# A change to a kernel

A Trainium2 kernel in raw Bass. Each change is traced through the code before it is run; then its result is given, and at the end why.

## The inputs

The reference program's inputs, by name, type and shape:

~~~text
L0_attn_x: float32 [32, 256, 128]
L0_attn_Wq: float32 [128, 128]
L0_attn_bq: float32 [128]
L0_attn_Wk: float32 [128, 128]
L0_attn_bk: float32 [128]
L0_attn_Wv: float32 [128, 128]
L0_attn_bv: float32 [128]
L0_attn_Wo: float32 [128, 128]
L0_attn_bo: float32 [128]
L0_attn_prior_lambda: float32 []
L0_ffn_gate_w: float32 [12, 128]
L0_ffn_expert_bias: float32 [12]
L0_ffn_w1: float32 [8, 256, 128]
L0_ffn_w2: float32 [8, 128, 256]
~~~

## The kernel

This version passes the check below. Parts that the changes do not touch are left out, as marked.

~~~python
from contextlib import ExitStack
import concourse.bass as bass
from concourse import mybir
F32 = mybir.dt.float32
F32R = mybir.dt.float32r
BF16 = mybir.dt.bfloat16
I32 = mybir.dt.int32
ALU = mybir.AluOpType
ACT = mybir.ActivationFunctionType
AX = mybir.AxisListType
P = 128
def wait(eng, sem, value):
    if not (isinstance(value, int) and value <= 0):
        eng.wait_ge(sem, value)
# ... lines 15 to 21 left out
def build(nc, x, wq, bq, wk, bk, wv, bv, wo, bo, lam, gate, ebias, w1, w2, ident, tri, prior, out, reach):
# ... lines 23 to 30 left out
    KT = L // P
# ... lines 32 to 34 left out
    SEG = ((0, 8), (8, 8), (16, 16), (32, 16), (48, 16), (0, 16), (16, 16), (32, 16), (48, 8), (56, 8))
    NSEG = len(SEG)
    HALF = 5
    TS = max(n for _, n in SEG)
    GS = 256
    groups = [(2 * n * P + FE * (GS - 1)) // GS for _, n in SEG]
    NG = max(groups)
    SLOTS = NG * GS
    FAR = float(8 * SLOTS)
    MAGIC = float(2 ** 23)
    WE = 1024
    RX, RY = 6, 4
    reach += reach % 2
    WIDE = 32 + 2 * reach
    assert reach <= L // 2 - 32
    def through(counts):
        total = [0]
        for c in counts:
            total.append(total[-1] + c)
        return total
    G0 = through(groups)
# ... lines 56 to 65 stand in the diff
        return sum(32 * SEG[i][1] for i in range(q % 2, q + 1, 2))
    assert D == P and FE * 256 == w1.shape[1] and KT == 2 and G * J == H and E == 12 and FE == 8
    sizes = sorted(set(groups))
    xg_all = {(n, i): nc.dram_tensor(f"xg{n}_{i}", (n * GS, 2 * D), BF16).ap() for n in sizes for i in range(2)}
    yg_all = {(n, i): nc.dram_tensor(f"yg{n}_{i}", (n * GS + 16, D), F32).ap() for n in sizes for i in range(2)}
    kq_kept = nc.dram_tensor("kq_kept", (P, 4, L), BF16).ap()
    xg = [xg_all[n, q % 2] for q, n in enumerate(groups)]
    yg = [yg_all[n, q % 2] for q, n in enumerate(groups)]
    with ExitStack() as ctx:
        def sb(name, shape, dt=F32):
            return ctx.enter_context(nc.sbuf_tensor(name, shape, dt))
        def sem(name):
            return ctx.enter_context(nc.semaphore(name))
        x_all = sb("x_all", [P, TILES * D])
# ... lines 80 to 97 left out
        meanvar = sb("meanvar", [P, TS, 2])
# ... lines 99 to 120 left out
        z_gain = sb("z_gain", [P, TS])
        z_scale = sb("z_scale", [P, 2, TS])
        z_bias = sb("z_bias", [P, 2, TS])
# ... lines 124 to 139 left out
        x_cols = sb("x_cols", [P, RX, 2, GS], BF16)
# ... lines 141 to 182 left out
        o_lo = sb("o_lo", [P, L], BF16)
        bo_parts = sb("bo_parts", [P, D], BF16)
        three_rows = sb("three_rows", [P, P], BF16)
        banks = ctx.enter_context(nc.psum_tensor("banks", [P, 8, 512], F32))
        x_in = [sem(f"x_in{s}") for s in range(HALF)]
        consts_in, w1_in, w2_in, gate_in, attn_in = (
            sem("consts_in"), sem("w1_in"), sem("w2_in"), sem("gate_in"), sem("attn_in"))
        zero_in = {k: sem(f"zero_in{k[0]}_{k[1]}") for k in xg_all}
        out_stored = sem("out_stored")
        pool_set, dve_set, pool_split, ffn_ready, tri_ready, attn_ready, attn_pool_ready = (
            sem("pool_set"), sem("dve_set"), sem("pool_split"), sem("ffn_ready"), sem("tri_ready"), sem("attn_ready"),
            sem("attn_pool_ready"))
        waits_met = sem("waits_met")
# ... lines 196 to 202 stand in the diff
        cols_in = [sem(f"cols_in{i}") for i in range(RX)]
        y_out = [sem(f"y_out{i}") for i in range(RY)]
        gathered = [sem(f"gathered{t}") for t in range(TS)]
        kq_in = [sem(f"kq_in{i}") for i in range(2)]
        kq_out = sem("kq_out")
        combined = sem("combined")
        A = {n: sem(f"a_{n}") for n in (
            "stats_done var_ready rstd_ready rstd_step norm_step xn_ready xn_turned xt_hi_ready xt_ready "
            "kq_done kq_hi_ready kq_ready v_done v_ready "
            "raw_done max_done max_step cols_ready cols_turned shift_ready "
            "st_done exp_done pv_done ot_ready ot_turned rden_step o_ready "
            "on_turned o_hi_ready o_ready2 proj_done x_added").split()}
        def tile_cols(t, n=1):
            return x_all[:, bass.ds(t * D, n * D)]
        block = ctx.enter_context(nc.Block())
        @block.sync
        def _(sp):
            x_tiles = x.rearrange("(n p) d -> p n d", p=P)
            xv = x_all[:].rearrange("p (n d) -> p n d", d=D)
            def load_x(q):
                t0, nt = SEG[q]
# ... lines 224 to 250 left out
            def load_cols(q, g):
# ... lines 252 to 254 left out
                wait(sp, C["up_done"], n + 1 - RX)
                sp.dma_start_transpose(x_cols[:, n % RX], xg[q][g * GS:(g + 1) * GS, :]).then_inc(cols_in[n % RX], 16)
            def store_y(q, g):
                n = G0[q] + g
                if g == 0 and q >= 2:
                    used = max((i for i in range(q) if groups[i] == groups[q] and i % 2 == q % 2), default=-1)
                    wait(sp, combined, T0[used + 1])
                wait(sp, C["y_ready"], n + 1)
                rows = yg[q][g * GS:(g + 1) * GS, :]
                sp.dma_start(rows.rearrange("(j p) d -> p j d", p=P), y_rows[:, n % RY]).then_inc(y_out[n % RY], 16)
            def store_out(q):
                t0, nt = SEG[q]
                sp.wait_ge(combined, T0[q + 1])
# ... lines 268 to 277 stand in the diff
                sp.wait_ge(A["kq_hi_ready"], b + 1)
                sp.wait_ge(A["kq_ready"], b + 1)
                wait(sp, kq_in[(b - 1) % 2], 96 * ((b - 1) // 2 + 1))
                for part, rows in enumerate((kq_hi, kq_lo)):
                    sp.dma_start(kq_kept[:, 2 * part:2 * part + 2, :], rows[:]).then_inc(kq_out, 16)
            def operand_rows(b):
                sp.wait_ge(kq_out, 32 * (b + 1))
                wait(sp, A["st_done"], 16 * (b - 1))
                for dst, which, parts in ((k_op, 1, (0, 0, 1)), (q_in, 0, (0, 1, 0))):
                    for r in range(3):
                        sp.dma_start(
                            dst[r::4, b % 2, :, :],
                            kq_kept[:, 2 * parts[r] + which, :].rearrange("(g i) c -> i g c", g=G)).then_inc(kq_in[b % 2], 16)
            experts(0)
            experts(1)
            load_x(3)
            clear(sizes[1], 0)
            load_x(4)
            clear(sizes[1], 1)
            keep_rows(0)
# ... lines 298 to 310 stand in the diff
            experts(9)
            store_out(7)
            store_out(8)
            store_out(9)
            sp.wait_ge(out_stored, 16 * (NSEG - HALF))
        U, Y, GR, TF = (0, 1), (2, 3), 4, 7
        ST, MX, PV, M = (0, 1, 4), (2, 3), 5, (6, 7)
        RK = 256
        @block.tensor
        def _(pe):
            def turn_tokens(q, k):
                m = K0[q] + k
                wait(pe, R["xn_ready"], m + 1)
# ... lines 324 to 336 left out
            def count_ranks(q):
                nt = SEG[q][1]
# ... lines 339 to 347 left out
            def route(q):
                nk = SEG[q][1] // 4
# ... lines 350 to 355 left out
            def load_owners(q, g):
                n = min(8, groups[q] - g)
                return nc.values_load_multi_w_load_instructions(
                    owner[0:1, q % 4, g:g + n], engines=[pe.engine], min_val=0, max_val=(FE - 1) * WE,
                    skip_runtime_bounds_check_because="owner is min(FE - 1) times WE")[1]
            def up(q, g, e):
                n = G0[q] + g
                pe.wait_ge(cols_in[n % RX], 16 * (n // RX + 1))
                wait(pe, C["hi_ready"], n - 1)
                hi, lo = x_cols[:, n % RX, 0, :], x_cols[:, n % RX, 1, :]
# ... lines 366 to 388 left out
            def experts(q, nxt=None):
                held = {}
                ng = groups[q]
                nk = SEG[nxt][1] // 4 if nxt else 0
                pe.wait_ge(R["owners_ready"], q + 1)
                f = 8 + 2 * nk if nk else 0
                for g in range(max(ng + 2, f + 4 if nk else 0)):
                    if g == 0:
                        held.update(zip(range(8), load_owners(q, 0)))
                    if g < ng:
                        up(q, g, held[g])
                    if g % 8 == 7 and g + 1 < ng:
                        held.update(zip(range(g + 1, g + 9), load_owners(q, g + 1)))
                    if 2 <= g < ng + 2:
                        down(q, g - 2, held.pop(g - 2))
                    if 8 <= g < f and g % 2 == 0:
                        turn_tokens(nxt, (g - 8) // 2)
                    if 9 <= g < f and g % 2 == 1:
                        gate_logits(nxt, (g - 9) // 2)
                    if nk and g == f + 3:
                        count_ranks(nxt)
# ... lines 410 to 415 left out
            def banks_back(q, nxt=None):
                pe.wait_ge(C["hi_ready"], G0[q + 1])
                pe.wait_ge(C["y_ready"], G0[q + 1])
                if nxt:
                    pe.wait_ge(R["xtf_ready"], K0[nxt + 1])
                    pe.wait_ge(R["ranks_read"], nxt + 1)
# ... lines 422 to 426 left out
            experts(0)
            experts(1, 2)
# ... lines 429 to 446 left out
            def raw_half(par, v, k):
                gp, qt, j = v // 8, v % 8 // 4, v % 4
                r, g = 32 * j, 2 * gp + k
                return pe.matmul(banks[:, MX[v % 2], bass.ts(k, L)],
                                 q_in[r:r + 32, par, g, bass.ts(qt, P)], k_op[r:r + 32, par, g, :],
                                 start=k == 0, stop=True, skip_group_check=True)
            def score_half(b, par, u, k):
                gp, kt, j = u // 8, u % 8 // 4, u % 4
                r, g = 32 * j, 2 * gp + k
                return pe.matmul(banks[:, ST[(16 * b + u) % 3], bass.ts(k, L)], k_op[r:r + 32, par, g, bass.ts(kt, P)],
                                 q_op[r:r + 32, g, :], start=k == 0, stop=True, skip_group_check=True)
            def four_scores(b, par, u, rb, rpar, v):
                if rb is not None:
                    pe.wait_ge(kq_in[rpar], 96 * (rb // 2 + 1))
                if b is not None:
                    wait(pe, A["shift_ready"], 2 * b + u // 8 + 1)
                for k in range(2):
                    for i in range(2):
                        if b is not None:
                            if k == 0:
                                wait(pe, A["exp_done"], 16 * b + u + i - 2)
                            score_half(b, par, u + i, k)
                        if rb is not None:
# ... lines 470 to 472 left out
            def add_band(bank, tile, r):
                i = 4 * tile + r
                c0, c1 = max(0, 32 * i - reach), min(L, 32 * i + 32 + reach)
                first = c0 - 32 * i + reach
                return pe.matmul(banks[32 * r:32 * r + 32, bank, :].rearrange("p (k c) -> p k c", k=2)[:, :, c0:c1],
                                 thirds[:], bc(band_parts[:, first:first + c1 - c0], 1, 2),
# ... lines 479 to 489 left out
            def weighted(b, par, w):
# ... lines 491 to 497 left out
                for j in range(J):
                    mm = pe.matmul(banks[32 * j:32 * j + 32, PV, bass.ts(k, L)],
                                   v_op[:, par, kt, J * (2 * gp + k) + j, :],
# ... lines 501 to 503 left out
            def turn_cols(b, par, gp):
# ... lines 505 to 511 left out
            def turn(b, par, ahead=True, main=True, behind=True):
                nxt = 1 - par
                for s in range(8):
                    rb, rpar, v = (b, par, 2 * s + 10) if s < 3 else (b + 1, nxt, 2 * s - 6)
                    raws = main if s < 3 else ahead
                    four_scores(b if main else None, par, 2 * s, rb if raws else None, rpar, v)
                    if raws:
                        prior_to_raws(v)
                    if main:
                        prior_to_scores(b, 2 * s)
                    if s == 0:
                        if behind:
                            weighted(b - 1, nxt, 6)
                    if s == 1:
                        if behind:
                            weighted(b - 1, nxt, 7)
                        if ahead:
# ... lines 529 to 536 left out
                    if s == 2:
                        if main:
                            weighted(b, par, 0)
                        if b + 2 < NBATCH:
                            turn_tokens_of(b + 2)
                    if s == 3:
                        if main:
                            weighted(b, par, 1)
                            wait(pe, A["v_ready"], min(b + 2, NBATCH))
                            turn_cols(b, par, 1)
                        if b + 2 < NBATCH:
                            project(b + 2)
                    if s == 4:
                        if main:
                            weighted(b, par, 2)
                        if behind:
                            wait(pe, A["ot_ready"], 2 * b)
                            wait(pe, A["o_ready2"], b - 1)
                            wait(pe, A["shift_ready"], 2 * b + 2 if main else 2 * b)
# ... lines 556 to 563 left out
                    if s == 5:
                        if main:
                            weighted(b, par, 3)
                        if behind:
# ... lines 568 to 571 left out
                    if s == 6:
                        if main:
                            weighted(b, par, 4)
                        if behind:
# ... lines 576 to 583 left out
                    if s == 7:
                        if ahead:
# ... lines 586 to 588 left out
                            turn_cols(b + 1, nxt, 0)
                        if main:
                            weighted(b, par, 5)
            turn_tokens_of(0)
            project(0)
            turn(-1, 1, main=False, behind=False)
            turn(0, 0, behind=False)
            for b in range(1, NBATCH - 1):
                if b in PHASES:
                    q, nxt = PHASES[b]
                    banks_left(b)
                    experts(q, nxt)
                    banks_back(q, nxt)
                turn(b, b % 2)
            turn(NBATCH - 1, 1, ahead=False)
            turn(NBATCH, 0, ahead=False, main=False)
            route(9)
            experts(8)
            experts(9)
        @block.scalar
        def _(act):
            def token_cols(q, k):
                m = K0[q] + k
                wait(act, R["xn_turned"], m + 1)
                wait(act, R["gate_done"], m - 1)
                act.activation(xt_f[:, k % 2, :], banks[:, TF, :], ACT.Copy).then_inc(R["xtf_ready"], 1)
            def weigh(q):
                wait(act, R["gap_ready"], q + 1)
                wait(act, R["weights_ready"], q)
                nt = SEG[q][1]
                act.activation(tanh_gap[:, 0:nt], gap[:, 0:nt], ACT.Tanh, scale=0.5).then_inc(R["tanh_ready"], 1)
            def route(q):
# ... lines 621 to 626 stand in the diff
                wait(act, C["lo_ready"], n - 2)
                act.activation(h_f[:, n % 3, :], banks[:, U[n % 2], :], ACT.Silu)
                wait(act, C["down_done"], n - 3)
                act.activation(h_hi[:, n % 4, :], banks[:, U[n % 2], :], ACT.Silu).then_inc(C["hi_ready"], 1)
            def take_y(q, g):
                n = G0[q] + g
                wait(act, C["down_done"], n + 1)
# ... lines 634 to 646 stand in the diff
                        token_cols(nxt, (g - 8) // 2)
                    if nk and g == f + 3:
# ... lines 649 to 655 stand in the diff
                wait(act, A["xn_turned"], b + 1)
                wait(act, A["v_done"], b)
                act.activation(a_xt_hi[:], banks[:, M[0], 0:L], ACT.Copy).then_inc(A["xt_hi_ready"], 1)
            def high_part(b):
                wait(act, A["kq_done"], b + 1)
                wait(act, kq_out, 32 * b)
                for which in range(2):
# ... lines 663 to 669 stand in the diff
                        wait(act, A["ot_turned"], 2 * b - 2)
                        act.activation(ot_sb[:, 2:4, :].rearrange("p g c -> p (g c)"),
                                       banks[:, PV, :], ACT.Copy).then_inc(A["ot_ready"], 1)
                    if s == 6 and main:
                        wait(act, A["pv_done"], 8 * b + 4)
                        wait(act, A["ot_turned"], 2 * b)
                        act.activation(ot_sb[:, 0:2, :].rearrange("p g c -> p (g c)"),
                                       banks[:, PV, :], ACT.Copy).then_inc(A["ot_ready"], 1)
                    for u in (2 * s, 2 * s + 1):
                        if main:
                            q = u // 4
                            wait(act, A["st_done"], 16 * b + u + 1)
# ... lines 682 to 687 stand in the diff
                        high_part(b + 2)
                    if s == 5 and behind:
                        wait(act, A["on_turned"], b)
                        wait(act, A["proj_done"], b - 1)
# ... lines 692 to 707 stand in the diff
            pool.memset(zeros[:], 0.0)
            pool.memset(scan0[:], 0.0)
            pool.memset(scan1[:], 0.0)
            pool.memset(scan2[:], 0.0)
            pool.memset(base[:], FAR)
            pool.memset(ones_h[:], 1.0)
            pool.iota(first_slot[:], pattern=[[GS, NG]], base=0, channel_multiplier=0,
                      allow_small_or_imprecise_dtypes=True)
            pool.iota(rank[:], pattern=[[-1, E]], base=E, channel_multiplier=0,
                      allow_small_or_imprecise_dtypes=True).then_inc(pool_set, 1)
            pool.memset(neg_half[:], -0.5)
            pool.memset(q_in[:], 0.0).then_inc(pool_set, 1)
            def token_root(q, h):
                pool.wait_ge(R["aggr_done"], H0[q] + h + 1)
                half = slice(8 * h, 8 * h + 8)
                pool.tensor_scalar(var_eps[:, half], meanvar[:, half, 1], EPS, 1.0, ALU.add,
                                   ALU.mult).then_inc(R["eps_added"], 1)
# ... lines 725 to 727 left out
            def token_roots(q):
                for h in range(SEG[q][1] // 8):
                    token_root(q, h)
            def pace(paced, c):
                if paced:
                    pool.wait_ge(paced[0], paced[1 + c])
            def scatter_rows(q, t0, t1, paced=None):
                if t0 == 0:
                    pool.wait_ge(R["split_done"], K0[q + 1])
                    pool.wait_ge(R["slots_ready"], q + 1)
                    pool.wait_ge(zero_in[groups[q], q % 2], 32)
                    if q >= 2:
                        pool.wait_ge(C["up_done"], G0[q - 1])
                for t in range(t0, t1):
                    for c in range(2):
                        pace(paced, c)
                        pool.indirect_dma_start(
# ... lines 745 to 753 stand in the diff
                        pool.wait_ge(y_out[r], 16 * ((G0[q + 1] - r + RY - 1) // RY))
                wait(pool, combined, T0[q] + t1 - TS)
                for t in range(t0, t1):
                    for c in range(2):
                        pace(paced, c)
                        i = (T0[q] + t) % TS
                        pool.indirect_dma_start(
                            y_back[:, i, c, :], None, yg[q],
                            bass.IndirectOffsetOnAxis(slots[:, q % 4, c, t:t + 1], 0)).then_inc(gathered[i], 16)
            def attention_constants():
                n = [0]
                def done(ins):
                    n[0] += 1
                    ins.then_inc(pool_split, 1)
                    pool.wait_ge(pool_split, n[0])
                def split(hi, lo, src):
                    done(pool.tensor_copy(hi, src))
                    return pool.tensor_tensor(lo, src, hi, ALU.subtract)
# ... lines 772 to 776 left out
                split(wq_hi[:], wq_lo[:], wq_s[:])
                split(wk_hi[:], wk_lo[:], wstage[:, 1, :])
                split(wv_hi[:], wv_lo[:], wstage[:, 2, :])
                split(wo_hi[:], wo_lo[:], wstage[:, 3, :]).then_inc(attn_pool_ready, 1)
            def root(S, b, n, ve, rs, mv):
                wait(pool, S["var_ready"], b + 1)
                alone(pool, waits_met)
                pool.tensor_scalar(ve[:], mv[:, :, 1], EPS, 1.0, ALU.add, ALU.mult).then_inc(S["rstd_step"], 1)
# ... lines 785 to 787 left out
            def norm_apply(S, b, tile0, n, mv, rs, dst):
                wait(pool, S["var_ready"], b + 1)
                wait(pool, S["xn_turned"], b)
                pool.tensor_tensor(dst[:], tile_cols(tile0, n).rearrange("p (t d) -> p t d", d=D),
                                   bc(mv[:, :, 0], 2, D), ALU.subtract).then_inc(S["norm_step"], 1)
                wait(pool, S["norm_step"], b + 1)
                wait(pool, S["rstd_ready"], b + 1)
                pool.tensor_tensor(dst[:], dst[:], bc(rs[:], 2, D), ALU.mult).then_inc(S["xn_ready"], 1)
# ... lines 796 to 798 left out
            def spread(rows, q, t0, t1, b, steps, first=0):
                n = 2 * (t1 - t0)
                normed = b + (first > 5)
                for t in range(t0, t1):
                    at = [first + (2 * (t - t0) + c) * steps // n for c in range(2)]
                    if normed * 8 + 6 <= b * 8 + at[0] and normed + 3 < NBATCH:
                        batch_norm(normed + 3)
                        normed += 1
                    same = at[0] == at[1]
                    counts = [16 * b + 2 * at[0] + (1 if same else 2), 16 * b + 2 * at[1] + 2]
                    rows(q, t, t + 1, (A["st_done"], *counts))
                if normed * 8 + 6 <= b * 8 + first + steps and normed + 3 < NBATCH:
                    batch_norm(normed + 3)
            def beside_block(rows, q, t0, t1, block, done="y_ready", root=True):
                n = 2 * (t1 - t0)
                ng = groups[block]
                halves = list(range(SEG[block + 1][1] // 8)) if root else []
                for i, t in enumerate(range(t0, t1)):
                    after = [1 + (2 * i + c) * ng // n for c in range(2)]
                    while halves and after[1] > 1 + 3 * halves[0]:
                        token_root(block + 1, halves.pop(0))
                    rows(q, t, t + 1, (C[done], G0[block] + after[0], G0[block] + after[1]))
            def norm_turns(b0, b1):
                for b in range(b0, b1):
                    batch_norm(b + 3)
            token_roots(0)
            scatter_rows(0, 0, 2)
            token_roots(1)
            scatter_rows(0, 2, 8)
            scatter_rows(1, 0, 8)
# ... lines 829 to 851 stand in the diff
            token_roots(9)
            beside_block(scatter_rows, 9, 0, 8, 8, "hi_ready", False)
            beside_block(gather_rows, 7, 12, 16, 9, "hi_ready", False)
            beside_block(gather_rows, 8, 0, 8, 9, "hi_ready", False)
            gather_rows(9, 0, 8)
        @block.vector
        def _(dve):
            def norm_stats(S, b, tile0, n, st, mv):
                q = next(i for i in range(HALF) if SEG[i][0] + SEG[i][1] > tile0)
                dve.wait_ge(combined, T0[q] + tile0 + n - SEG[q][0])
                wait(dve, S["stats_done"], b)
                for t in range(n):
                    i = dve.bn_stats(st[:, t, :], tile_cols(tile0 + t))
# ... lines 865 to 876 left out
            def token_stats(q, k):
                t0 = SEG[q][0]
                if k == 0 and q < HALF:
                    dve.wait_ge(x_in[q], 16)
                if k == 0 and q >= HALF:
                    dve.wait_ge(A["x_added"], (t0 + SEG[q][1]) // KT)
                for t in range(4 * k, 4 * k + 4):
                    i = dve.bn_stats(stats[:, t, :], tile_cols(t0 + t))
                i.then_inc(R["stats_done"], 1)
            def token_moments(q, h):
                dve.wait_ge(R["stats_done"], K0[q] + 2 * h + 2)
                wait(dve, R["xn_ready"], K0[q])
                for t in range(8 * h, 8 * h + 8):
                    i = dve.bn_aggr(meanvar[:, t, :], stats[:, t, :])
                i.then_inc(R["aggr_done"], 1)
            def token_norm(q, k, c):
                dve.wait_ge(R["rstd_done"], H0[q] + k // 2 + 1)
                wait(dve, R["xn_turned"], K0[q])
                for t in range(4 * k + 2 * c, 4 * k + 2 * c + 2):
                    i = dve.tensor_scalar(xn[:, t, :], tile_cols(SEG[q][0] + t), meanvar[:, t, 0:1],
                                          rstd[:, t:t + 1], ALU.subtract, ALU.mult)
                if c == 1:
                    i.then_inc(R["xn_ready"], 1)
            def token_parts(q, k):
# ... lines 901 to 907 left out
                dve.tensor_tensor(xs[:, q % 2, four, D:2 * D], xn[:, four, :], xs[:, q % 2, four, 0:D],
                                  ALU.subtract).then_inc(R["split_done"], 1)
            def first_choice(q):
                nt = SEG[q][1]
# ... lines 912 to 916 left out
                link(dve.tensor_tensor(ranked[:, 0:nt], eq[:, 0:nt], bc(rank[:], 1, nt), ALU.mult))
                link(dve.tensor_reduce(first0[:, 0:nt], ranked[:, 0:nt], AX.X, ALU.max))
                link(dve.tensor_tensor(hot0[:, 0:nt], bc(rank[:], 1, nt), bc(first0[:, 0:nt], 2, E), ALU.is_equal))
            def second_choice(q):
                nt = SEG[q][1]
                link(dve.scalar_tensor_tensor(masked[:, 0:nt], hot0[:, 0:nt], LOWEST, logits[:, 0:nt], ALU.mult, ALU.add))
                link(dve.tensor_reduce(top1[:, 0:nt], masked[:, 0:nt], AX.X, ALU.max))
                wait(dve, R["tanh_ready"], q)
                dve.tensor_tensor(gap[:, 0:nt], top0[:, 0:nt], top1[:, 0:nt], ALU.subtract).then_inc(R["gap_ready"], 1)
                link(dve.tensor_tensor(eq[:, 0:nt], masked[:, 0:nt], bc(top1[:, 0:nt], 2, E), ALU.is_equal))
                link(dve.tensor_tensor(ranked[:, 0:nt], eq[:, 0:nt], bc(rank[:], 1, nt), ALU.mult))
# ... lines 928 to 930 left out
                dve.tensor_tensor(chosen[:, 0:nt * E].rearrange("p (t e) -> p t e", e=E), hot0[:, 0:nt], hot1[:, 0:nt],
                                  ALU.add).then_inc(R["chosen_ready"], 1)
            def weights(q):
                nt = SEG[q][1]
                dve.wait_ge(R["tanh_ready"], q + 1)
                dve.tensor_scalar(wts[:, q % 4, 0, 0:nt], tanh_gap[:, 0:nt], 0.25, 0.25, ALU.mult, ALU.add)
                dve.tensor_scalar(wts[:, q % 4, 1, 0:nt], tanh_gap[:, 0:nt], -0.25, 0.25, ALU.mult,
                                  ALU.add).then_inc(R["weights_ready"], 1)
                dve.wait_ge(R["weights_ready"], q + 1)
                dve.scalar_tensor_tensor(z0[:, 0:nt], first0[:, 0:nt], float(E - FE), wts[:, q % 4, 0, 0:nt], ALU.is_le, ALU.mult)
                link(dve.scalar_tensor_tensor(z1[:, 0:nt], first1[:, 0:nt], float(E - FE), wts[:, q % 4, 1, 0:nt],
                                              ALU.is_le, ALU.mult))
                link(dve.tensor_tensor(w_zero[:, 0:nt], z0[:, 0:nt], z1[:, 0:nt], ALU.add))
# ... lines 944 to 950 stand in the diff
                counts = banks[:, GR, RK + nt * E:RK + nt * E + FE]
                link(dve.tensor_scalar(n_shift[:], counts, 1.0 / GS, (GS - 1.0) / GS - 0.5 + 0.5 / GS,
                                       ALU.mult, ALU.add))
                link(dve.tensor_scalar(n_round[:], n_shift[:], MAGIC, None, ALU.add))
                link(dve.tensor_scalar(scan0[:, 4:], n_round[:], -MAGIC, float(GS), ALU.add, ALU.mult))
                link(dve.tensor_tensor(scan1[:, 4:], scan0[:, 4:], scan0[:, 3:3 + FE], ALU.add))
                link(dve.tensor_tensor(scan2[:, 4:], scan1[:, 4:], scan1[:, 2:2 + FE], ALU.add))
                link(dve.tensor_tensor(ends[:], scan2[:, 4:], scan2[:, 0:FE], ALU.add))
                dve.tensor_tensor(past[:], bc(first_slot[0:1, :], 2, FE), bc(ends[0:1, :], 1, NG), ALU.is_ge)
                link(dve.tensor_tensor(base[:, 0:FE], ends[:], scan0[:, 4:], ALU.subtract))
            def token_slots(q):
                link(dve.tensor_reduce(owner_f[:], past[:], AX.X, ALU.add))
                dve.tensor_scalar(owner[:, q % 4, 0:NG], owner_f[:], FE - 1.0, float(WE), ALU.min,
                                  ALU.mult).then_inc(R["owners_ready"], 1)
                nt = SEG[q][1]
# ... lines 966 to 968 left out
                dve.tensor_tensor(pick0[:, 0:nt], slot_e[:, 0:nt], hot0[:, 0:nt], ALU.mult)
                link(dve.tensor_tensor(pick1[:, 0:nt], slot_e[:, 0:nt], hot1[:, 0:nt], ALU.mult))
# ... lines 971 to 973 left out
                dve.tensor_scalar(slots[:, q % 4, 1, 0:nt], slot1[:, 0:nt], float(groups[q] * GS), None,
                                  ALU.min).then_inc(R["slots_ready"], 1)
            def route(q):
                nk = SEG[q][1] // 4
# ... lines 978 to 990 left out
            def combine(q, t):
                n = T0[q] + t
                dve.wait_ge(gathered[n % TS], 32 * (n // TS + 1))
                dve.wait_ge(R["zero_added"], T0[q + 1])
                xt = tile_cols(SEG[q][0] + t)
                link(dve.scalar_tensor_tensor(xt, y_back[:, n % TS, 0, :], wts[:, q % 4, 0, t:t + 1], xt,
                                              ALU.mult, ALU.add))
                dve.scalar_tensor_tensor(xt, y_back[:, n % TS, 1, :], wts[:, q % 4, 1, t:t + 1], xt,
                                         ALU.mult, ALU.add).then_inc(combined, 1)
            def low_part(q, g):
# ... lines 1001 to 1003 left out
                dve.tensor_tensor(h_lo[:, n % 4, :], h_f[:, n % 3, :], h_hi[:, n % 4, :],
                                  ALU.subtract).then_inc(C["lo_ready"], 1)
            def experts(q, nxt=None):
                ng = groups[q]
                nk = SEG[nxt][1] // 4 if nxt else 0
                f = 8 + 2 * nk if nk else 0
                for g in range(max(ng, f + 6 if nk else 0)):
                    if g < ng:
                        low_part(q, g)
                    if g in (0, 1, 3, 4) and g - (g > 2) < nk:
                        token_stats(nxt, g - (g > 2))
                    if g in (2, 5) and g // 5 < nk // 2:
                        token_moments(nxt, g // 5)
                    if 5 <= g < 5 + 2 * nk:
                        token_norm(nxt, (g - 5) // 2, (g - 5) % 2)
                    if 7 <= g < f - 1 and g % 2 == 1:
                        token_parts(nxt, (g - 7) // 2)
                    if nk and g == f:
                        first_choice(nxt)
                    if nk and g == f + 1:
                        second_choice(nxt)
                    if nk and g == f + 4:
                        weights(nxt)
                        expert_bases(nxt)
                    if nk and g == f + 5:
                        token_slots(nxt)
                    if q == 8 and g < 12:
                        combine(7, g)
                if q == 3:
                    for t in range(4, 8):
                        combine(2, t)
# ... lines 1035 to 1040 left out
            def first_weights():
                dve.wait_ge(w1_in, 16)
                done(dve.tensor_copy(wv4[:, :, 0:256], w1_f))
                dve.tensor_tensor(wv4[:, :, 256:512], w1_f, wv4[:, :, 0:256],
                                  ALU.subtract).then_inc(ffn_ready, 1)
            def second_weights():
                dve.wait_ge(w2_in, 16)
                done(dve.tensor_copy(wv4[:, :, 512:768], w2_f))
                dve.tensor_tensor(wv4[:, :, 768:1024], w2_f, wv4[:, :, 512:768],
                                  ALU.subtract).then_inc(ffn_ready, 1)
                dve.wait_ge(attn_in, 192)
                dve.tensor_scalar(wq_s[:], wstage[:, 0, :], QSCALE, None, ALU.mult).then_inc(dve_set, 1)
                n[0] += 1
            def attention_constants():
                dve.tensor_scalar(bias_col[:, 0:1], bias_col[:, 0:1], QSCALE, None, ALU.mult)
# ... lines 1056 to 1065 left out
                done(dve.tensor_tensor(bo_b[:], bo_b[:], bo_parts[:], ALU.subtract))
                dve.tensor_copy(bo_parts[32:33, :], bo_b[32:33, :])
                done(dve.tensor_copy(bo_parts[64:65, :], bo_b[64:65, :]))
                dve.tensor_tensor(bo_parts[64:65, :], bo_b[64:65, :], bo_parts[64:65, :], ALU.subtract)
                done(dve.tensor_scalar(band[:], band[:], lam_b[0:96, 0:1], None, ALU.mult))
                done(dve.tensor_copy(band_parts[:], band[:]))
                done(dve.tensor_tensor(band[:], band[:], band_parts[:], ALU.subtract))
                dve.tensor_copy(band_parts[32:64, :], band[32:64, :])
                done(dve.tensor_copy(band_parts[64:96, :], band[64:96, :]))
                dve.tensor_tensor(band_parts[64:96, :], band[64:96, :], band_parts[64:96, :],
                                  ALU.subtract).then_inc(attn_ready, 1)
# ... lines 1077 to 1085 left out
            experts(0)
            attention_constants()
            experts(1, 2)
# ... lines 1089 to 1098 left out
            def columns(b, gp):
# ... lines 1100 to 1104 left out
                dve.tensor_scalar(hi, rm, -1.0, None, ALU.mult).then_inc(A["max_step"], 1)
                wait(dve, A["max_step"], 2 * b + gp + 1)
                dve.scalar_tensor_tensor(lo, rm, -1.0, hi, ALU.mult, ALU.subtract).then_inc(A["cols_ready"], 1)
            def merge(b, par, gp):
                wait(dve, A["cols_turned"], 2 * b + gp + 1)
                dve.wait_ge(kq_in[par], 96 * (b // 2 + 1))
                wait(dve, A["st_done"], 16 * b - 8 + 8 * gp)
                two = slice(2 * gp, 2 * gp + 2)
                dve.tensor_tensor(q_op[:, two, :].rearrange("p g c -> p (g c)"),
                                  banks[:, M[1], :].bitcast(BF16)[:, 0:2 * L],
                                  q_in[:, par, two, :].rearrange("p g c -> p (g c)"), ALU.add).then_inc(A["shift_ready"], 1)
            def token_low(b):
                wait(dve, A["xt_hi_ready"], b + 1)
                dve.tensor_tensor(a_xt_lo[:], banks[:, M[0], 0:L], a_xt_hi[:], ALU.subtract).then_inc(A["xt_ready"], 1)
            def low_part_of(b):
                wait(dve, A["kq_hi_ready"], b + 1)
                for which in range(2):
                    i = dve.scalar_tensor_tensor(kq_lo[:, which, :], banks[:, M[0], bass.ts(which, L)],
                                                 bias_col[:, which:which + 1], kq_hi[:, which, :], ALU.add, ALU.subtract)
                i.then_inc(A["kq_ready"], 1)
            def turn(b, par, ahead=True, main=True, behind=True):
                nxt = 1 - par
                q, t0, t1 = ADDS.get(b, (0, 0, 0))
                for s in range(8):
                    rb, v = (b, 2 * s + 10) if s < 3 else (b + 1, 2 * s - 6)
                    raws = main if s < 3 else ahead
                    if s == 6 and behind:
                        wait(dve, A["o_hi_ready"], b)
                        wait(dve, A["proj_done"], b - 1)
                        dve.tensor_tensor(o_lo[:], banks[:, M[1], 0:L], o_hi[:],
                                          ALU.subtract).then_inc(A["o_ready2"], 1)
# ... lines 1136 to 1138 left out
                    if s == 3 and main:
                        merge(b, par, 1)
                    if s == 7 and ahead:
                        merge(b + 1, nxt, 0)
                    if s == 2 and main:
# ... lines 1144 to 1148 left out
                    if s == 1 and ahead:
                        wait(dve, A["v_done"], b + 2)
                        dve.tensor_tensor(v_op[:, nxt, :, :, 0:HD],
# ... lines 1152 to 1154 left out
                    if s == 4 and behind:
# ... lines 1156 to 1160 left out
                        dve.tensor_tensor(o_n[:].rearrange("p q (h d) -> p q h d", d=HD), ov[:, :, :, 0:HD],
                                          bc(rden[:], 3, HD), ALU.mult).then_inc(A["o_ready"], 1)
                    if s == 5 and b + 3 < NBATCH:
                        batch_stats(b + 3)
                    if s == 6 and ahead:
                        columns(b + 1, 0)
                    if s == 7 and behind:
                        wait(dve, A["proj_done"], b)
                        wait(dve, A["x_added"], b - 1)
                        xt = tile_cols(KT * (b - 1), KT)
                        dve.tensor_tensor(xt, banks[:, M[0], 0:KT * D], xt,
                                          ALU.add).then_inc(A["x_added"], 1)
                    for t in range(t0, t1):
                        if s == (4 if main else 2) + (t - t0) // (2 if t1 - t0 > 4 else 1):
# ... lines 1175 to 1183 left out
            turn(-1, 1, main=False, behind=False)
            turn(0, 0, behind=False)
            for b in range(1, NBATCH - 1):
                if b in PHASES:
                    experts(*PHASES[b])
                turn(b, b % 2)
            turn(NBATCH - 1, 1, ahead=False)
            turn(NBATCH, 0, ahead=False, main=False)
            route(9)
            experts(8)
            experts(9)
            for t in range(12, 16):
                combine(7, t)
            for t in range(SEG[8][1]):
                combine(8, t)
            for t in range(SEG[9][1]):
# ... lines 1200 to 1239 left out
~~~

## The check

Each version is built for the chip and then run in the instruction-level simulator with its race detector on. The run must end, and the outputs must be finite and agree with the reference within bounds. A version can fail by a data race, a semaphore race, a deadlock, NaN or inf, wrong values, a read of memory that it has not written, or a refusal by the build. The simulator fills memory that was never written with NaN and refuses most reads of bytes that still belong to an earlier tile.

## Change 1, to the kernel above

~~~diff
--- before.py
+++ after.py
@@ -56,10 +56,10 @@
     T0 = through(n for _, n in SEG)
     K0 = through(n // 4 for _, n in SEG)
     H0 = through(n // 8 for _, n in SEG)
-    PHASES = {4: (2, 3), 7: (3, 4), 11: (4, 5), 17: (5, 6), 25: (6, 7), 29: (7, 8)}
+    PHASES = {4: (2, 3), 7: (3, 4), 12: (4, 5), 18: (5, 6), 25: (6, 7), 29: (7, 8)}
     ADDS = {-1: (0, 4, 8), 0: (1, 0, 2), 1: (1, 2, 6), 2: (1, 6, 8), 4: (2, 0, 4), 7: (2, 8, 12), 8: (2, 12, 16),
             29: (6, 0, 8), 30: (6, 8, 16)}
-    for first, q in ((11, 3), (17, 4), (23, 5)):
+    for first, q in ((12, 3), (18, 4), (24, 5)):
         for i in range(4):
             ADDS[first + i] = (q, 4 * i, 4 * i + 4)
     def landed(q):
@@ -196,7 +196,7 @@
         R = {n: sem(f"r_{n}") for n in (
             "stats_done aggr_done eps_added rstd_done xn_ready xn_turned xtf_ready gate_done hi_done split_done "
             "step gap_ready tanh_ready weights_ready chosen_ready ranked_done ranks_read "
-            "owners_ready slots_ready zero_added").split()}
+            "owners_ready slots_ready zero_ready zero_added").split()}
         C = {n: sem(f"c_{n}") for n in (
             "up_done hi_ready lo_ready down_done y_ready").split()}
         scattered = [sem(f"scattered{i}") for i in range(2)]
@@ -268,10 +268,12 @@
                 sp.dma_start(out_tiles[:, t0:t0 + nt, :], xv[:, t0:t0 + nt, :]).then_inc(out_stored, 16)
             out_tiles = out.rearrange("(n p) d -> p n d", p=P)
             AHEAD = RX + 3
-            def experts(q, begun=0):
+            def experts(q, begun=0, b=None):
                 for g in range(groups[q] + AHEAD):
                     if begun <= g < groups[q]:
                         load_cols(q, g)
+                    if b is not None and g == AHEAD + 3:
+                        operand_rows(b)
                     if g >= AHEAD:
                         store_y(q, g - AHEAD)
             def keep_rows(b):
@@ -298,13 +300,14 @@
             operand_rows(0)
             for b in range(-1, NBATCH - 2):
                 if b in PHASES:
-                    experts(PHASES[b][0], RX)
+                    experts(PHASES[b][0], RX, b + 1)
                 keep_rows(b + 2)
                 if b + 1 in PHASES:
                     for g in range(RX):
                         load_cols(PHASES[b + 1][0], g)
-                operand_rows(b + 2)
-                if b == 27:
+                else:
+                    operand_rows(b + 2)
+                if b == 28:
                     store_out(5)
             store_out(6)
             experts(8)
@@ -621,6 +624,11 @@
                 for k in range(SEG[q][1] // 4):
                     token_cols(q, k)
                 weigh(q)
+            def add_zero_expert(q, t):
+                wait(act, R["zero_ready"], q + 1)
+                xt = tile_cols(SEG[q][0] + t)
+                act.activation(xt, xt, ACT.Identity, bias=z_bias[:, q % 2, t:t + 1],
+                               scale=z_scale[:, q % 2, t:t + 1]).then_inc(R["zero_added"], 1)
             def silu(q, g):
                 n = G0[q] + g
                 wait(act, C["up_done"], n + 1)
@@ -634,13 +642,16 @@
                 wait(act, y_out[n % RY], 16 * (n // RY))
                 act.activation(y_rows[:, n % RY].rearrange("p j d -> p (j d)"), banks[:, Y[n % 2], 0:GS],
                                ACT.Copy).then_inc(C["y_ready"], 1)
-            def experts(q, nxt=None):
+            def experts(q, nxt=None, zero=()):
                 ng = groups[q]
                 nk = SEG[nxt][1] // 4 if nxt else 0
                 f = 8 + 2 * nk if nk else 0
                 for g in range(max(ng + 2, f + 4 if nk else 0)):
                     if g < ng:
                         silu(q, g)
+                    if 4 <= g:
+                        for i in zero[2 * (g - 4):2 * (g - 4) + 2]:
+                            add_zero_expert(*i)
                     if 2 <= g < ng + 2:
                         take_y(q, g - 2)
                     if 8 <= g < f and g % 2 == 0:
@@ -649,7 +660,7 @@
                         weigh(nxt)
             route(0)
             route(1)
-            experts(0)
+            experts(0, None, [(q, t) for q in range(2) for t in range(8)])
             experts(1, 2)
             act.wait_ge(attn_ready, 1)
             def token_cols_of(b):
@@ -663,7 +674,7 @@
                     i = act.activation(kq_hi[:, which, :], banks[:, M[0], bass.ts(which, L)], ACT.Identity,
                                        bias=bias_col[:, which:which + 1])
                 i.then_inc(A["kq_hi_ready"], 1)
-            def turn(b, par, ahead=True, main=True, behind=True):
+            def turn(b, par, ahead=True, main=True, behind=True, zero=0):
                 for s in range(8):
                     if s == 2 and behind:
                         wait(act, A["pv_done"], 8 * b)
@@ -682,6 +693,9 @@
                             wait(act, A["pv_done"], 8 * b + 2 * q - 2)
                             act.activation(probs[:, q % 2, u % 4, :], banks[:, ST[(16 * b + u) % 3], :],
                                            ACT.Exp).then_inc(A["exp_done"], 1)
+                    if zero:
+                        for c in range(SEG[zero][1] // 8):
+                            add_zero_expert(zero, s * (SEG[zero][1] // 8) + c)
                     if s == 2 and b + 2 < NBATCH:
                         token_cols_of(b + 2)
                     if s == 3 and b + 2 < NBATCH:
@@ -692,16 +706,16 @@
                         act.activation(o_hi[:], banks[:, M[1], 0:L], ACT.Copy).then_inc(A["o_hi_ready"], 1)
             token_cols_of(0)
             high_part(0)
-            turn(-1, 1, main=False, behind=False)
+            turn(-1, 1, main=False, behind=False, zero=2)
             turn(0, 0, behind=False)
             for b in range(1, NBATCH - 1):
                 if b in PHASES:
                     experts(*PHASES[b])
-                turn(b, b % 2)
+                turn(b, b % 2, zero=PHASES[b][1] if b in PHASES else 0)
             turn(NBATCH - 1, 1, ahead=False)
             turn(NBATCH, 0, ahead=False, main=False)
             route(9)
-            experts(8)
+            experts(8, None, [(9, t) for t in range(8)])
             experts(9)
         @block.gpsimd
         def _(pool):
@@ -745,9 +759,6 @@
                             xg[q], bass.IndirectOffsetOnAxis(slots[:, q % 4, c, t:t + 1], 0),
                             xs[:, q % 2, t, :], None, bounds_check=groups[q] * GS - 1,
                             oob_is_err=False).then_inc(scattered[q % 2], 16)
-                    xt = tile_cols(SEG[q][0] + t)
-                    pool.tensor_scalar(xt, xt, z_scale[:, q % 2, t:t + 1], z_bias[:, q % 2, t:t + 1], ALU.mult,
-                                       ALU.subtract).then_inc(R["zero_added"], 1)
             def gather_rows(q, t0, t1, paced=None):
                 if t0 == 0:
                     for r in range(RY):
@@ -829,23 +840,26 @@
             attention_constants()
             beside_block(gather_rows, 0, 0, 8, 1)
             norm_turns(-3, 0)
-            spread(gather_rows, 1, 0, 8, 0, 16)
-            spread(scatter_rows, 2, 0, 16, 2, 16)
+            spread(gather_rows, 1, 0, 8, 0, 11)
+            spread(scatter_rows, 2, 0, 16, 1, 18, 3)
+            norm_turns(3, 4)
             token_roots(3)
             spread(gather_rows, 2, 0, 4, 4, 4)
-            spread(scatter_rows, 3, 0, 16, 4, 20, 4)
+            spread(scatter_rows, 3, 0, 16, 4, 17, 4)
+            norm_turns(6, 7)
             beside_block(gather_rows, 2, 4, 16, 3)
             spread(scatter_rows, 4, 0, 16, 7, 32)
+            norm_turns(11, 12)
             beside_block(gather_rows, 3, 0, 12, 4)
-            spread(gather_rows, 3, 12, 16, 11, 8)
-            spread(scatter_rows, 5, 0, 16, 12, 32)
-            norm_turns(16, 17)
+            spread(gather_rows, 3, 12, 16, 12, 8)
+            spread(scatter_rows, 5, 0, 16, 13, 32)
+            norm_turns(17, 18)
             beside_block(gather_rows, 4, 0, 12, 5)
-            spread(gather_rows, 4, 12, 16, 17, 8)
-            spread(scatter_rows, 6, 0, 16, 18, 32)
-            spread(gather_rows, 5, 0, 12, 22, 24)
-            beside_block(gather_rows, 5, 12, 16, 6)
-            spread(scatter_rows, 7, 0, 16, 25, 32)
+            spread(gather_rows, 4, 12, 16, 18, 8)
+            spread(scatter_rows, 6, 0, 16, 19, 32)
+            spread(gather_rows, 5, 0, 8, 23, 16)
+            beside_block(gather_rows, 5, 8, 16, 6)
+            spread(scatter_rows, 7, 0, 16, 25, 28)
             beside_block(gather_rows, 6, 0, 16, 7)
             spread(scatter_rows, 8, 0, 8, 29, 8)
             spread(gather_rows, 7, 0, 12, 30, 16)
@@ -944,7 +958,8 @@
                 wait(dve, R["zero_added"], T0[max(q - 1, 0)])
                 link(dve.tensor_tensor(z_gain[:, 0:nt], w_zero[:, 0:nt], rstd[:, 0:nt], ALU.mult))
                 dve.tensor_scalar(z_scale[:, q % 2, 0:nt], z_gain[:, 0:nt], 1.0, None, ALU.add)
-                dve.tensor_tensor(z_bias[:, q % 2, 0:nt], z_gain[:, 0:nt], meanvar[:, 0:nt, 0], ALU.mult)
+                dve.scalar_tensor_tensor(z_bias[:, q % 2, 0:nt], z_gain[:, 0:nt], -1.0, meanvar[:, 0:nt, 0], ALU.mult,
+                                         ALU.mult).then_inc(R["zero_ready"], 1)
             def expert_bases(q):
                 nt = SEG[q][1]
                 dve.wait_ge(R["ranked_done"], q + 1)
~~~

### Trace

1. The hunks in order.
 - `PHASES` moves 11 to 12 and 17 to 18; the `ADDS` loop moves 11, 17, 23 to 12, 18, 24. These set when blocks run and when `combine` runs.
 - `R` gains `zero_ready`.
 - SP `experts` gains `b` and calls `operand_rows(b)` at `g == AHEAD + 3`. The SP main loop skips `operand_rows` before a phase, and `store_out(5)` moves to b == 28.
 - ACT gains `add_zero_expert`, which writes `x_all` in place and reads `z_scale` and `z_bias`. It is called from `experts` (`zero` list) and from `turn` (`zero`).
 - Pool loses the zero-expert `tensor_scalar` in `scatter_rows`. Its schedule of `spread`, `norm_turns` and `beside_block` calls changes.
 - DVE `weights` writes a negated `z_bias` and increments `zero_ready`.

2. `PHASES` and `ADDS`. Does attention still find its rows combined? Segment 3 is tiles 32 to 47, which are batches 16 to 23. `batch_stats(b + 3)` takes batch 16 in turn 13 at s = 5. `ADDS[12] = (3, 0, 4)` combines tiles 32 to 35 in turn 12. Batch 19, in turn 16, needs t = 6 and 7, done in turn 13. Segment 4 starts with batch 24 in turn 21, and its adds run in turns 18 to 21 with t = 0 to 3 in turn 18. `token_stats(5)` waits `x_added` for 8; eleven turns with `behind` stand before b = 12. Segment 6 needs 16 and has 17. These close by the counts.

3. SP. `operand_rows(b + 2)` is skipped when b + 1 is a phase. Iteration b + 1 then calls `experts(PHASES[b][0], RX, b + 1)`, whose own b is one higher, so it issues the same batch. For phase 4, iteration 3 runs `keep_rows(5)` and iteration 4 issues `operand_rows(5)` at g = 12. `groups` is (2·16·128 + 8·255)//256 = 23 for a 16-tile segment, so the loop reaches g = 31 and the call is met once. Its waits are `kq_out` 192 and `st_done` 64; turn 3 gives 64 before the PE enters `experts(2)`. `keep_rows(6)` then waits for batch 5 rows already issued. `store_out(5)` at b = 28 needs `combined` at T0[6], reached in turn 27. No cycle here.

4. ACT's zero expert. `experts(0)` has groups (2048 + 2040)//256 = 15, so g runs to 16; g = 4 to 11 takes two of the 16 entries each, all covered. `turn(-1, zero=2)` does 2 per s over 8 steps, 16 tiles. Turns 4, 7, 12, 18 and 25 do segments 3 to 7 with 16 each, turn 29 does segment 8 with one per s, and `experts(8)` does segment 9. The order is 0 to 9, so `zero_added` matches T0.
 `combine(q)` waits T0[q+1]: `combine(2, 0)` in turn 4 needs 32, met by turn -1.
 The reuse of `z_scale[:, q % 2]` is guarded by `wait(dve, R["zero_added"], T0[max(q - 1, 0)])`, which covers segment q - 2.

5. Operands and values. ACT computes func(scale·in + bias), so x·(1 + gain) - gain·mean is the old expression with the sign moved into `z_bias`. Scale and bias are [P, 1] per-partition pointers, which the Trainium skill's ScalarE page allows. The `zero_ready` increment sits on the last of the DVE writes; `z_scale` is written just before on the same engine, and VectorE is strict FIFO by the Trainium skill's TensorE page. The earlier `token_norm` reads of x precede it on that queue, with `link` chains after them. No fault follows from printed lines.

6. Pool's new schedule. `batch_norm` must run once for every batch, 0 to 31: 64 tiles, KT = 2, NBATCH = 32 (`token_stats(9)` waits `x_added` for 64/2 = 32, reached by `turn(NBATCH, ...)`). In `spread`, `normed` starts at b (plus one if `first > 5`) and `batch_norm(normed + 3)` fires when `normed * 8 + 6 <= b * 8 + at[0]`, with a last test against `first + steps`.
 - `norm_turns(-3, 0)`: batches 0, 1, 2.
 - `spread(gather_rows, 1, 0, 8, 0, 11)`: batch 3 at at ≥ 6; the next needs 14 against 11.
 - `spread(scatter_rows, 2, 0, 16, 1, 18, 3)`: at ≥ 6 gives 4, at ≥ 14 gives 5; the next needs 30 against 8 + 21 = 29. `norm_turns(3, 4)` gives 6.
 - `spread(scatter_rows, 3, 0, 16, 4, 17, 4)`: 7 and 8; next 54 against 53. `norm_turns(6, 7)` gives 9.
 - `spread(scatter_rows, 4, 0, 16, 7, 32)`: 10 to 13, the last at at[0] = 30. `norm_turns(11, 12)` gives 14.
 - `spread(gather_rows, 3, 12, 16, 12, 8)`: 15. `spread(scatter_rows, 5, ..., 13, 32)`: 16 to 19. `norm_turns(17, 18)`: 20.
 - `spread(gather_rows, 4, 12, 16, 18, 8)`: 21. `spread(scatter_rows, 6, ..., 19, 32)`: 22 to 25.
 - `spread(gather_rows, 5, 0, 8, 23, 16)`: 26 at 6, 27 at at[0] = 14.

7. The last one: `spread(scatter_rows, 7, 0, 16, 25, 28)`. at[0] = 2t·28//32. `normed` 25 fires at 6 (batch 28), 26 at 14 (batch 29), 27 at 22 (t = 13: 26·28//32 = 22, batch 30). `normed` 28 needs 230 ≤ 200 + at[0], at ≥ 30, while t = 15 gives 30·28//32 = 26. The closing test is 230 ≤ 200 + 28 = 228, false. With 32 steps t = 15 gave at[0] = 30 and fired.
 Does a later call make it up? `beside_block(gather_rows, 6, ...)` only calls `token_root`. `spread(scatter_rows, 8, 0, 8, 29, 8)` starts at `normed = 29`, and 29 + 3 < 32 is false; the spread at 30 likewise. No `norm_turns(28, 29)` stands between them, unlike after the other shortened runs. `batch_norm(31)` is never issued.

8. Following it. The body of `batch_norm` is left out, but `norm_apply` is the printed increment of `A["xn_ready"]` and runs on Pool. In turn 29 the PE at s = 2 calls `turn_tokens_of(31)`, which needs the 32nd normed batch; its wait line is left out, but it turns the rows `norm_apply` produces. The PE stops there with `st_done` short of turn 29's end. Pool is by then in `spread(scatter_rows, 8, ...)`, pacing on `A["st_done"]` up to 16·29 + 2·7 + 2 = 480; PE in s = 2 reaches only about 470. Pool waits for the PE, and the PE for a norm that Pool's program does not contain. Even if Pool were freed, no increment is left.

9. Forecast. Nothing printed earlier races or misreads: the riskiest other access, ACT's in-place write of `x_all`, is ordered by `zero_ready` and `zero_added`. The missing 32nd normalisation is met on every schedule, in turn 29, and ends in a wait that nothing satisfies.

Verdict before the run: it deadlocks (chance of passing: 4 in 100).

### Result

The version deadlocked.

~~~text
DeadlockException: Deadlock detected!
simulate(): machine quiescent with 6 timeline(s) still parked — deadlock:
  Core 0: PE is stuck at I-23735 (EventSemaphore, just before kernel.py:440): a_xn_ready (Sem186) is 31 and must be >= 32. Everything found on this core that adds to it has run; PL I-32746 (TensorTensor, kernel.py:806) is the last in program order.
  Core 0: DVE is stuck at I-37949 (TensorTensor, kernel.py:1133): a_xt_hi_ready (Sem188) is 31 and must be >= 32. ACT I-30257 (Activation, kernel.py:669) would add 1, but comes 1 instruction after I-30256, where ACT is stuck.
  Core 0: SP is stuck at I-1166 (EventSemaphore, just before kernel.py:284): a_kq_hi_ready (Sem191) is 31 and must be >= 32. ACT I-30269 (Activation, kernel.py:674) would add 1, but comes 9 instructions after I-30256, where ACT is stuck.
  Core 0: PL is stuck at I-32953 (RegisterMove, just before kernel.py:758): a_st_done (Sem201) is 470 and must be >= 471. PE I-23763 (Matmult, kernel.py:480) would add 1, but comes 23 instructions after I-23735, where PE is stuck; 41 more instructions would add to it.
  Core 0: ACT is stuck at I-30256 (EventSemaphore, just before kernel.py:669): a_xn_turned (Sem187) is 31 and must be >= 32. PE I-23737 (Matmult, kernel.py:440) would add 1, but comes 2 instructions after I-23735, where PE is stuck.
~~~

## Trying a fix

Step 7 found it. The PE's `a_xn_ready` at 31 of 32 lacks `batch_norm(31)`, dropped by `spread(scatter_rows, 7, 0, 16, 25, 28)`. Pool's 471 is t = 3 of segment 8. The repair must supply turn 28's norm; `norm_turns(28, 29)` does so and keeps the shortened schedule.

~~~diff
--- before.py
+++ after.py
@@ -861,4 +861,5 @@
             beside_block(gather_rows, 5, 8, 16, 6)
             spread(scatter_rows, 7, 0, 16, 25, 28)
+            norm_turns(28, 29)
             beside_block(gather_rows, 6, 0, 16, 7)
             spread(scatter_rows, 8, 0, 8, 29, 8)
~~~

The new call issues `batch_norm(31)` once, after batches 28 to 30 and before Pool enters block 7. Its `var_ready` comes from `batch_stats(31)` in turn 28 and its `xn_turned` of 31 from that turn's `turn_tokens_of(30)`, so neither needs later Pool work. The counts for batches 0 to 30 close already. The remaining risk is the tail that the deadlock hid: segment 8's zero expert on ACT, `route(9)` and `experts(8)` with its zero list, all apparently ordered by `zero_ready` and `zero_added`. Chance of passing: 88 in 100.

The patched version passed the check.

The pass confirms that one `batch_norm(31)` was missing and that the tail the deadlock hid runs; it was not run on a chip. The patch cures the fault and adds no wait line. It gives up pacing that norm among segment 7's scatters; the shortened schedule stays. The bodies of `batch_norm` and `batch_stats` are left out, so the forecast's account of their waits rests on a likely reading. No other printed place loses a batch.

## Why change 1 failed

The rule, from the code: a wait must have enough increments in the program, whatever the pace of the engines.

Before the change, the 32 steps of segment 7's scatter protected it: t = 15 had `at[0]` = 30, just the threshold for the last batch. A chip would hang too (not run); the Trainium skill's hang page names unsatisfiable semaphore waits as a cause.

The trace in hindsight. The forecast before the run was right, and step 7 decided it. In step 8 the PE's wait lay in left-out lines, and the message confirms it.

Three wordings in step 7 are false. "`normed` 25 fires at 6": 6 is only the threshold; `at[0]` goes from 5 at t = 3 to 7 at t = 4, so it fires at 7. "unlike after the other shortened runs": the others are gather 1 (16 to 11), scatter 3 (20 to 17) and gather 5 (24 to 16), and only scatter 3 is followed by `norm_turns`. "only calls `token_root`": `beside_block` also calls `rows`, here `gather_rows`, which prints no `batch_norm`.

Step 5 leaned on FIFO order and on `link`, whose body is left out. The patched version keeps those lines and passes, so the simulator accepts what steps 2 to 5 cover; that says nothing of the chip.

To carry over. When a schedule call that also issues paced side work, such as `spread` with `batch_norm`, gets a new start or step count, enumerate the side work over all calls and check that every batch is issued once, the last included.
